# A change to a kernel

A Trainium2 kernel in raw Bass. Each change is traced through the code before it is run; then its result is given, and at the end why.

## The inputs

From the reference program:

~~~python
kernel_name = 'mk_prb_d1_jaxref_r4_5bc7a8'
_drawn_inputs = setup_inputs
def setup_inputs(seed: int=0):
    np.random.seed(seed)
    _w = jnp.asarray
    def _L0_attn_setup():
        import jax, jax.numpy as jnp
        import numpy as np
        D_MODEL = 256
        N_HEADS = 16
        D_HEAD = D_MODEL // N_HEADS
        WIN = 64
        NEG_INF = -1e+30
        def _band_mask(nb: int):
            ti = jnp.arange(WIN)[:, None]
            tj = jnp.arange(2 * WIN)[None, :]
            base = (tj >= ti + 1) & (tj <= ti + WIN)
            first = base & (tj >= WIN)
            rest = jnp.broadcast_to(base, (nb - 1, WIN, 2 * WIN))
            return jnp.concatenate([first[None], rest], axis=0)
        key = jax.random.key(seed)
        k1, k2, k3 = jax.random.split(key, 3)
        B, L = (4, 1024)
        x = jax.random.normal(k1, (B, L, D_MODEL), dtype=jnp.float32)
        w_qkv = jax.random.normal(k2, (D_MODEL, 3 * D_MODEL), dtype=jnp.float32) * (1.0 / np.sqrt(D_MODEL))
        w_out = jax.random.normal(k3, (D_MODEL, D_MODEL), dtype=jnp.float32) * (1.0 / np.sqrt(D_MODEL))
        return {'x': x, 'w_qkv': w_qkv, 'w_out': w_out}
    _L0_attn_in = _L0_attn_setup()
    def _L0_ffn_setup():
        import jax, jax.numpy as jnp
        import numpy as np
        E = 8
        K = 2
        CAP_FACTOR = 1.0
        key = jax.random.key(seed)
        k0, k1, k2, k3 = jax.random.split(key, 4)
        B, S, M, H = (4, 512, 256, 1024)
        x = jax.random.normal(k0, (B, S, M), jnp.float32)
        wg = jax.random.normal(k1, (M, E), jnp.float32) * 0.02
        w1 = jax.random.normal(k2, (E, M, H), jnp.float32) * 0.02
        b1 = jnp.zeros((E, H), jnp.float32)
        w2 = jax.random.normal(k3, (E, H, M), jnp.float32) * 0.02
        b2 = jnp.zeros((E, M), jnp.float32)
        return {'x': x, 'wg': wg, 'w1': w1, 'b1': b1, 'w2': w2, 'b2': b2}
    _L0_ffn_in = _L0_ffn_setup()
    _d = {'L0_attn_x': _L0_attn_in['x'], 'L0_attn_w_qkv': _L0_attn_in['w_qkv'], 'L0_attn_w_out': _L0_attn_in['w_out'], 'L0_ffn_wg': _L0_ffn_in['wg'], 'L0_ffn_w1': _L0_ffn_in['w1'], 'L0_ffn_b1': _L0_ffn_in['b1'], 'L0_ffn_w2': _L0_ffn_in['w2'], 'L0_ffn_b2': _L0_ffn_in['b2']}
    _x0 = _d['L0_attn_x']
    _d['L0_attn_x'] = jax.random.normal(jax.random.fold_in(jax.random.key(seed), 1), (4, 1024, 256), dtype=_x0.dtype)
    del _x0
    return _d
def setup_inputs(seed=0):
    import zlib
    import numpy as np
    out = dict(_drawn_inputs(seed))
    spreads = {'L0_ffn_b1': (0.0, 0.1), 'L0_ffn_b2': (0.0, 0.1)}
    factors = {}
    for name, (base, spread) in spreads.items():
        noise = np.random.default_rng([zlib.crc32(name.encode()), seed]).standard_normal(out[name].shape)
        drawn = base * np.exp(spread * noise) if base else spread * noise
        out[name] = jnp.asarray(drawn.astype(out[name].dtype))
    for name, factor in factors.items():
        out[name] = (out[name] * factor).astype(out[name].dtype)
    return out
~~~

## The kernel

This version passes the check below. Parts that the changes do not touch are left out, as marked.

~~~python
import concourse.bass as bass
from concourse import mybir
from contextlib import ExitStack
fp32 = mybir.dt.float32
fp32r = mybir.dt.float32r
bf16 = mybir.dt.bfloat16
u32 = mybir.dt.uint32
i32 = mybir.dt.int32
ALU = mybir.AluOpType
ACT = mybir.ActivationFunctionType
AX = mybir.AxisListType
P = 128
B, L, D = 4, 1024, 256
N = B * L
KD = D // P
NT = N // P
E, K, H = 8, 2, 1024
CAP = K * N // E
HC = H // P
ST = CAP // P
HALF = CAP // 2
NH, DH, WIN = 16, 16, 64
# ... lines 23 to 28 left out
def alone(eng, sem, value):
    eng.wait_ge(sem, value)
    eng.sem_inc(Mem.passed, 1)
def split_products(pe, out, pairs, n_start=True, n_stop=True):
    last, n = None, 3 * len(pairs)
# ... lines 34 to 39 left out
def norm_phase(nc, m, x, xn_dram, wg, b1, w_qkv, w_out, w1):
    G, C = 4, 4
    TURNS = NT // (G * C)
    ctx = ExitStack()
    with ctx:
        sb = lambda n, s, d: ctx.enter_context(nc.sbuf_tensor(n, s, d))
        sem = lambda n: ctx.enter_context(nc.semaphore(n))
        ps = lambda n: ctx.enter_context(nc.psum_tensor(n, [P, 512], fp32))
        each = lambda n: [sem(f"{n}{c}") for c in range(C)]
        xin = [sb(f"n_xin{c}", [P, TURNS * G, D], fp32) for c in range(C)]
        xnb = [sb(f"n_xn{c}", [P, TURNS * G, D], fp32) for c in range(C)]
        stats = sb("n_stats", [P, TURNS * C, G, 6], fp32)
        total, gap, spread, gap2, mean, var, std, rstd, shift = (
            sb(f"n_{n}", [P, TURNS * C, G], fp32)
            for n in ("total", "gap", "spread", "gap2", "mean", "var", "std", "rstd", "shift"))
        warm = sb("n_warm", [P, 512], bf16)
# ... lines 56 to 62 stand in the diff
        wgs = sb("n_wg", [P, KD, E], fp32)
        raw_b1 = sb("n_rawb1", [E * HC, P], fp32)
        psT = [ps(f"n_psT{i}") for i in range(4)]
        psL, psX, psB = ps("n_psL"), ps("n_psX"), ps("n_psB")
        x_in = [sem(f"n_x_in{i}") for i in range(TURNS * C)]
        norm_done, xn_out = each("n_norm_done"), sem("n_xn_out")
        wg_in, w_in, weights_in, warm_set = sem("n_wg_in"), sem("n_w_in"), sem("n_weights_in"), sem("n_warm_set")
# ... lines 70 to 75 stand in the diff
        xv = x.rearrange("b (t p) d -> p (b t) d", p=P)
        xnv = xn_dram.rearrange("(t p) d -> p t d", p=P)
        block = ctx.enter_context(nc.Block())
        TD = KD * C
        def normalise(eng, n, tiles):
            i, c = n // C, n % C
            for j in tiles:
                eng.tensor_scalar(xnb[c][:, i * G + j, :], xin[c][:, i * G + j, :], mean[:, n, j:j + 1], rstd[:, n, j:j + 1],
                                  ALU.subtract, ALU.mult).then_inc(norm_done[c], 1)
        @block.sync
        def _(sp):
            for i in range(TURNS):
                for c in range(C):
                    t = (i * C + c) * G
                    sp.dma_start(xin[c][:, i * G:(i + 1) * G, :], xv[:, t:t + G, :]).then_inc(x_in[i * C + c], 16)
            sp.dma_start(m.raw_qkv[:, :, :], w_qkv.rearrange("(k p) n -> p k n", p=P)).then_inc(weights_in, 16)
            sp.dma_start(m.raw_out[:, :, :], w_out.rearrange("(k p) n -> p k n", p=P)).then_inc(weights_in, 16)
            sp.dma_start(m.raw1[:, :, :], w1[0].rearrange("(k p) h -> p k h", p=P)).then_inc(weights_in, 16)
# ... lines 94 to 98 left out
            sp.wait_ge(weights_in, 48)
            sp.wait_ge(xn_out, 16 * TURNS * C)
        @block.gpsimd
        def _(pool):
            pool.memset(m.eye[:, :], 0.0).then_inc(made, 1)
# ... lines 104 to 113 stand in the diff
                pool.wait_ge(made, n)
                for first in range(2):
                    for s in range(2):
                        part = m.mask[s * WIN:(s + 1) * WIN, first, :]
                        pool.affine_select(out=part, in_=part, compare_op=ALU.is_ge, fill=NEG,
                                           base=-1 if sign == 1 else WIN, pattern=[[sign, 2 * WIN]],
                                           channel_multiplier=-sign).then_inc(made, 1)
# ... lines 121 to 126 stand in the diff
                ins.then_inc(chain, 1)
                dve.wait_ge(chain, value)
            def statistics(n):
                dve.wait_ge(x_in[n], 16)
                for j in range(G):
                    ins = dve.bn_stats(stats[:, n, j, :], xin[n % C][:, n // C * G + j, :])
                return ins
            def variances(q, ins):
                pair = slice(2 * q, 2 * q + 2)
# ... lines 136 to 145 left out
            def finish(q):
                pair = slice(2 * q, 2 * q + 2)
                dve.wait_ge(std_done, q + 1)
                dve.reciprocal(rstd[:, pair, :], std[:, pair, :]).then_inc(recip_done, 1)
                dve.wait_ge(recip_done, q + 1)
# ... lines 151 to 157 stand in the diff
            for q in range(PAIRS):
                statistics(2 * q)
                if q:
                    finish(q - 1)
                variances(q, statistics(2 * q + 1))
            finish(PAIRS - 1)
            dve.wait_ge(consts, 3)
# ... lines 165 to 170 stand in the diff
        def _(act):
            act.dma_start(wgs[:, :, :], wg.rearrange("(k p) e -> p k e", p=P)).then_inc(wg_in, 16)
            act.dma_start(raw_b1[:, :], b1.rearrange("e (c p) -> (e c) p", p=P)).then_inc(w_in, 16)
            act.sem_inc(xT_done, 4)
            act.sem_inc(lT_copied, 1)
            act.sem_inc(l_copied, 1)
            act.wait_ge(consts, 3)
            act.activation(warm_out[:, :], eps[:, :], ACT.Sqrt)
            def roots(q):
                pair = slice(2 * q, 2 * q + 2)
                act.wait_ge(var_done, q + 1)
                act.activation(std[:, pair, :], var[:, pair, :], ACT.Sqrt, bias=eps[:, 0:1]).then_inc(std_done, 1)
            def scaled(q):
                act.wait_ge(rstd_done, q + 1)
# ... lines 185 to 191 stand in the diff
                act.wait_ge(lT_done, i + 2)
                act.activation(lT[:, :], psL[:, :], ACT.Copy).then_inc(lT_copied, 1)
            def logits_in(i):
                act.wait_ge(l_done, i + 1)
                act.activation(m.logits[:, i * C * G:(i + 1) * C * G, :].rearrange("p (c j) e -> p j c e", c=C),
                               psX[:, :].rearrange("p (j c r) -> p j c r", j=G, c=C)[:, :, :, 0:E],
                               ACT.Copy).then_inc(l_copied, 1)
            roots(0)
            for n in range(TURNS * C):
# ... lines 201 to 210 stand in the diff
                if c == 1 and i:
                    logits_in(i - 1)
            logits_out(TURNS - 1)
            logits_in(TURNS - 1)
        @block.tensor
        def _(pe):
# ... lines 217 to 221 left out
            pe.wait_ge(consts, 3)
            pe.wait_ge(wg_in, 16)
            for i in range(TURNS):
                for c in range(C):
                    pe.wait_ge(norm_done[c], G * (i + 1))
                    pe.wait_ge(xT_done, i * TD + KD * (c + 1))
# ... lines 228 to 232 left out
                pe.wait_ge(xT_done, 4 + (i + 1) * TD)
# ... lines 234 to 245 left out
            pe.transpose(psB[:, 0:E * HC], raw_b1[:, :], m.eye[0:E * HC, 0:E * HC]).then_inc(b1_t, 1)
def route_phase(nc, m, xn_dram, w2, b2):
    C = K * NT
    ctx = ExitStack()
    with ctx:
        sb = lambda n, s, d: ctx.enter_context(nc.sbuf_tensor(n, s, d))
        sem = lambda n: ctx.enter_context(nc.semaphore(n))
# ... lines 253 to 288 stand in the diff
        sh_done = sem("r_sh_done")
        ex_done = sem("r_ex_done")
        oh_done = sem("r_oh_done")
# ... lines 292 to 307 stand in the diff
            sp.wait_ge(late_in, 16 * (1 + E))
            sp.wait_ge(item_free, 2 * 2 + UT)
            sp.dma_start(m.vs0[0:WIN, 1:UT, :], m.va0[WIN:P, 0:UT - 1, :]).then_inc(m.shift_in, 16)
# ... lines 311 to 353 stand in the diff
                                             psA[n % 2][:, :].rearrange("p (n t) -> p n t", t=WIN),
                                             ACT.Copy, scale=m.parity[:, s:s + 1])
                else:
                    ins = act.activation(m.k0[:, n // 2, WIN:WIN + UL], psA[n % 2][:, :], ACT.Copy)
                ins.then_inc(item_free, 1)
            for g in range(C // R):
# ... lines 360 to 383 stand in the diff
                w = slice(n % 2 * D + n // 2 * P, n % 2 * D + (n // 2 + 1) * P)
                split_products(pe, psA[n % 2][:, :],
                               [(m.wqkv_h[:, k, w], m.wqkv_l[:, k, w], xTh[:, k, :], xTl[:, k, :])
                                for k in range(KD)]).then_inc(item_done, 1)
            pe.matmul(tab_ps[:, 0:2 * E * ST], zeros[:, :], zeros[:, :], start=True, stop=False)
            for g in range(C // R):
                pe.wait_ge(item_free, 4 + g - 1)
                tile, vc = slice(g * P, (g + 1) * P), slice(2 * D, 3 * D)
                split_products(pe, psA[g % 2][:, 0:D],
                               [(xTh[:, k, tile], xTl[:, k, tile], m.wqkv_h[:, k, vc], m.wqkv_l[:, k, vc])
                                for k in range(KD)]).then_inc(item_done, 1)
# ... lines 395 to 400 left out
            pe.matmul(tab_ps[:, 0:2 * E * ST], zeros[:, :], zeros[:, :], start=False, stop=True).then_inc(tab_done, 1)
        @block.vector
        def _(dve):
            count = [0]
            def link(ins):
                count[0] += 1
                ins.then_inc(chain, 1)
# ... lines 408 to 470 stand in the diff
                                          ALU.mult, ALU.add))
def moe_phase(nc, m, xn_dram, w1, w2, y_dram):
    YR, FR = len(m.y_out), 4
    ctx = ExitStack()
    with ctx:
        sb = lambda n, s, d: ctx.enter_context(nc.sbuf_tensor(n, s, d))
        sem = lambda n: ctx.enter_context(nc.semaphore(n))
        ps = lambda n: ctx.enter_context(nc.psum_tensor(n, [P, 512], fp32))
        raw1, raw2, w1h, w1l = m.raw1, m.raw2, m.w1h, m.w1l
# ... lines 480 to 489 left out
        raw1_in, raw2_in, xnr_in = sem("m_raw1_in"), sem("m_raw2_in"), sem("m_xnr_in")
# ... lines 491 to 513 left out
        def _(sp):
# ... lines 515 to 533 left out
        def _(pool):
# ... lines 535 to 560 left out
        def _(act):
# ... lines 562 to 564 left out
            def x_high(e, groups):
# ... lines 566 to 588 left out
        def _(dve):
# ... lines 590 to 593 left out
            def x_low(e, groups):
# ... lines 595 to 626 left out
        def _(pe):
# ... lines 628 to 640 left out
            def body(e, last):
# ... lines 642 to 656 left out
                for s in range(ST):
# ... lines 658 to 660 left out
                    pe.wait_ge(yb_done, e * ST + s + 1)
# ... lines 662 to 667 left out
def attention_phase(nc, m, x, xn_dram, y_dram, out):
    UT = L // 2 // P
    UL = UT * P
    UB = UL // WIN
# ... lines 672 to 678 stand in the diff
        [("o", t) for t in range(UT)] + [("v", t) for t in range(UT)]
    NI = len(ITEMS)
    O_FIRST = 2 + 2 * KD
    PRO = NI - UT
    PARTS = {"x": UT, "q": 3 * KD, "k": 3 * KD, "o": 3 * KD, "v": 3 * KD}
# ... lines 684 to 687 left out
    for i, (kind, _) in enumerate(ITEMS):
# ... lines 689 to 694 left out
    PR, PTR, YG = 8, 8, 4
    GRP = 4
    ctx = ExitStack()
    with ctx:
        sb = lambda n, s, d: ctx.enter_context(nc.sbuf_tensor(n, s, d))
        sem = lambda n: ctx.enter_context(nc.semaphore(n))
        ps = lambda n: ctx.enter_context(nc.psum_tensor(n, [P, 512], fp32))
        two = lambda n: [sem(f"{n}{i}") for i in range(2)]
        xnr = m.xnr
        xTh, xTl = sb("a_xTh", [P, KD, UL], fp32r), sb("a_xTl", [P, KD, UL], fp32r)
        qz = [m.q0, sb("a_q1", [P, 2, UB, 2, WIN], fp32)]
        kT = [m.k0, sb("a_k1", [P, 2, WIN + UL], fp32)]
# ... lines 707 to 711 left out
        sums = sb("a_sums", [P, PR, BLK], fp32)
        rsum = sb("a_rsum", [P, PR, BLK], fp32)
# ... lines 714 to 720 left out
        psA = [ps("a_psA0"), ps("a_psA1")]
        psS = [ps(f"a_psS{i}") for i in range(3)]
        bank_of = (0, 1, 0, 2)
        psP = [ps("a_psP0"), ps("a_psP1")]
        psO = ps("a_psO")
        xn_in = sem("a_xn_in")
# ... lines 727 to 732 stand in the diff
        pv_done = sem("a_pv_done")
        o_even, o_free, o_high, o_low = (sem(f"a_o_{n}") for n in ("even", "free", "high", "low"))
        res_in, res_out = two("a_res_in"), two("a_res_out")
# ... lines 736 to 742 left out
        BS, HB = 2 * STEPS, NI
# ... lines 744 to 774 left out
        def _(sp):
            sp.sem_inc(xn_in, 32)
            sp.sem_inc(shift_in, 16)
            sp.dma_start(res[0][:, :, :], xv[:, 0:UT, :]).then_inc(res_in[0], 16)
            sp.dma_start(res[1][:, :, :], xv[:, UT:2 * UT, :]).then_inc(res_in[1], 16)
            def shifts(u):
                sp.dma_start(vs[u][0:WIN, 0:1, :], va[1 - u][WIN:P, UT - 1:UT, :]).then_inc(shift_in, 16)
                sp.dma_start(vs[u][0:WIN, 1:UT, :], va[u][WIN:P, 0:UT - 1, :]).then_inc(shift_in, 16)
                sp.dma_start(vs[u][WIN:P, :, :], va[u][0:WIN, :, :]).then_inc(shift_in, 16)
            def store(b, u, i, first, last):
                for j in (i - 1, i):
                    alone(sp, item_free[j % 2], count(b, u, j, first, last) + 1)
                sp.dma_start(ov[:, bass.ds(b * 2 * UT + (u - 1) * UT, UT), :], res[1 - u][:, :, :])\
                    .then_inc(res_out[1 - u], 16)
# ... lines 789 to 794 stand in the diff
                            .then_inc(xn_in, 16)
                    if not (first and u == 0):
                        store(b, u, O_FIRST + UT - 1, first, last)
                        if not end:
                            alone(sp, res_out[1 - u], 16 * (b + u))
                            sp.dma_start(res[1 - u][:, :, :], xv[:, bass.ds(b * 2 * UT + (u + 1) * UT, UT), :])\
# ... lines 801 to 805 left out
            def tail(b):
                for j in (NI - 2, NI - 1):
                    sp.wait_ge(item_free[j % 2], count(b, 1, j, False, True) + 1)
                sp.dma_start(ov[:, (UNITS - 1) * UT:UNITS * UT, :], res[1][:, :, :]).then_inc(res_out[1], 16)
# ... lines 810 to 813 left out
        def _(pool):
            slots = m.slots[:, :].rearrange("p (k t) -> p k t", k=K)
# ... lines 816 to 839 left out
        def _(act):
            def read_item(kind, j, u, n, bank):
# ... lines 842 to 846 left out
                elif kind == "q":
                    for s in range(2):
                        ins = act.activation(qz[u][:, j, :, s, :], psA[bank][:, :].rearrange("p (n t) -> p n t", n=UB),
# ... lines 850 to 856 left out
            def steps(b, ts, first, last):
                for t in ts:
# ... lines 859 to 867 left out
                    if g is not None and g % GRP == GRP - 1:
                        act.wait_ge(o_free, b * (BS // GRP) + g // GRP + 1)
                        act.activation(o_cols(oTh, g), of[:, g // GRP % 2, :, :], ACT.Copy).then_inc(o_high, 1)
                    for i, u, kind, j in ended(lagged(t, LAG_I, first), first, last):
                        if kind == "v" and j == 0:
                            act.wait_ge(shift_in, 48 * (b * 2 + u + 1))
                            if not (first and u == 0):
                                act.wait_ge(pv_done, (b * 2 + u) * (STEPS // GRP))
                        read_item(kind, j, (1 - u) % 2, count(b, u, i, first, last), i % 2)
                    if t < BS:
                        r = t % PR
                        for j in range(BLK):
                            act.wait_ge(max_done, (b * BS + t) * BLK + j + 1)
                            e = pr[:, r, j, :]
                            act.activation(e, e, ACT.Exp, scale=-1.0, bias=nmax[:, r, j:j + 1],
                                           accum_out=sums[:, r, j:j + 1]).then_inc(exp_done, 1)
            batches(act, lambda b, first, last: steps(b, range(BS), first, last),
                    lambda b: steps(b, range(BS, BS + LAG_O + 1), False, True))
        @block.vector
        def _(dve):
            def read_item(kind, j, u, n, bank, xh_count):
                if kind == "x":
                    dve.wait_ge(x_high, xh_count)
# ... lines 891 to 897 stand in the diff
                for t in ts:
                    if t < BS:
                        r = t % PR
                        if not (first and t < PR):
                            dve.wait_ge(t_done[t % 2], b * STEPS + (t - PR) // 2 + 1)
                        alone(dve, s_done, b * BS + t + 1)
                        for j in range(BLK):
                            band = 1 if t < STEPS and t // GRP % 2 == 0 and j == 0 else 0
                            dve.tensor_tensor_reduce(
                                out=pr[:, r, j, :], in0=psS[bank_of[t % 4]][:, j * P:(j + 1) * P],
# ... lines 908 to 916 stand in the diff
                        if not (first and g < PTR):
                            dve.wait_ge(pv_done, b * (BS // GRP) + (g - PTR) // GRP + 1)
                        dve.tensor_copy(pT[:, g % PTR, :, :].rearrange("p c q -> p (c q)"), psP[g % 2][:, :])\
# ... lines 920 to 927 left out
                    if g is not None and g < BS and g % 2 == 0:
# ... lines 929 to 931 left out
                        if i == 0:
                            dve.wait_ge(res_in[u], 16 * (b + (g // STEPS + 2) // 2))
                        dve.wait_ge(yg_in[i % YG], 16 * (ub * (K * UT // YG) + i // YG + 1))
                        if k == 1:
                            dve.wait_ge(acc, ub * K * UT + i)
# ... lines 937 to 961 left out
        def _(pe):
            def product(kind, j, u, n, bank, xn_count, o_count, parts):
# ... lines 964 to 974 left out
                for part in parts:
# ... lines 976 to 983 left out
                    xT = lambda low: xTl if low else xTh
# ... lines 985 to 992 left out
                if parts[-1] == PARTS[kind] - 1:
                    last.then_inc(item_done[bank], 1)
            for i in range(2):
                pe.sem_inc(item_done[i], PRO // 2)
            def scores(b, t, first):
                u, s = t // STEPS % 2, t % STEPS
                if s == 0:
# ... lines 1000 to 1005 stand in the diff
                for j in range(BLK):
                    blk = half * BLK + j
                    for i in range(2):
                        c = (s + i) % GRP
                        rows = slice(32 * c, 32 * c + 32)
                        ins = pe.matmul(psS[bank_of[(t + i) % 4]][:, j * P:(j + 1) * P],
                                        qz[u][rows, mt, blk, :, :].rearrange("p s t -> p (s t)"),
                                        kT[u][rows, mt, blk * WIN:blk * WIN + 2 * WIN], start=True, stop=True)
                        if j == BLK - 1:
                            ins.then_inc(s_done, 1)
            def steps(b, ts, first, last):
                for t in ts:
                    g = lagged(t, LAG_T, first)
                    if g is not None and g < BS:
                        pe.wait_ge(norm_done, (b * BS + g + 1) * BLK)
                        if not (first and g < 2):
                            pe.wait_ge(pT_done[g % 2], b * STEPS + g // 2)
                        for j in range(BLK):
                            ins = pe.transpose(psP[g % 2][:, j * P:(j + 1) * P], pr[:, g % PR, j, :], m.eye[:, :])
                        ins.then_inc(t_done[g % 2], 1)
                    g = lagged(t, LAG_V, first)
                    if g is not None and g < BS and g % GRP == GRP - 1:
# ... lines 1028 to 1035 left out
                        for j in range(BLK):
                            blk = half * BLK + j
                            v = (va if blk % 2 else vs)[g // STEPS % 2]
                            for c in range(GRP):
                                heads = slice(mt * P + 32 * c, mt * P + 32 * (c + 1))
                                ins = pe.matmul(psO[32 * c:32 * (c + 1), j * P:(j + 1) * P],
# ... lines 1042 to 1059 left out
def build(nc, x, w_qkv, w_out, wg, w1, b1, w2, b2, out):
    ctx = ExitStack()
    with ctx:
        sb = lambda n, s, d: ctx.enter_context(nc.sbuf_tensor(n, s, d))
        xn_dram = nc.dram_tensor("xn_scratch", (N, D), fp32, kind="Internal").ap()
# ... lines 1065 to 1067 left out
        m.eye = sb("eye", [P, P], fp32)
        m.mask = sb("mask", [P, 2, 2 * WIN], fp32)
        m.logits = sb("logits", [P, NT, E], fp32)
        m.wqkv_h, m.wqkv_l = sb("wqkv_h", [P, KD, 3 * D], fp32r), sb("wqkv_l", [P, KD, 3 * D], fp32r)
        m.wout_h, m.wout_l = sb("wout_h", [P, KD, D], fp32r), sb("wout_l", [P, KD, D], fp32r)
        m.gates = sb("gates", [P, K * NT], fp32)
        m.slots = sb("slots", [P, K * NT], u32)
        m.token_of = sb("token_of", [P, E * ST], u32)
        m.yb = sb("y", [P, 4, D], fp32)
        m.y_out = [ctx.enter_context(nc.semaphore(f"y_out{i}")) for i in range(4)]
        tiles, tokens = L // 2 // P, L // 2
        m.xnr, m.va0, m.vs0 = (sb(n, [P, tiles, D], fp32) for n in ("xnr", "va0", "vs0"))
# ... lines 1080 to 1082 left out
        m.shift_in = ctx.enter_context(nc.semaphore("shift_in"))
        with ExitStack() as inner:
            m.b1T = inner.enter_context(nc.sbuf_tensor("b1T", [P, E * HC], fp32))
            m.b2b = inner.enter_context(nc.sbuf_tensor("b2b", [P, E, D], fp32))
            m.raw1 = inner.enter_context(nc.sbuf_tensor("raw1", [P, KD, H], fp32))
            m.raw2 = inner.enter_context(nc.sbuf_tensor("raw2", [P, HC, D], fp32))
            m.w1h = inner.enter_context(nc.sbuf_tensor("w1h", [P, KD, H], fp32r))
# ... lines 1090 to 1095 stand in the diff
            moe_phase(nc, m, xn_dram, w1, w2, y_dram)
        attention_phase(nc, m, x, xn_dram, y_dram, out)
_INS = ['L0_attn_x', 'L0_attn_w_qkv', 'L0_attn_w_out', 'L0_ffn_wg', 'L0_ffn_w1', 'L0_ffn_b1', 'L0_ffn_w2',
# ... lines 1099 to 1114 left out
~~~

## The check

Each version is built for the chip and then run in the instruction-level simulator with its race detector on. The run must end, and the outputs must be finite and agree with the reference within bounds. A version can fail by a data race, a semaphore race, a deadlock, NaN or inf, wrong values, a read of memory that it has not written, or a refusal by the build. The simulator fills memory that was never written with NaN and refuses most reads of bytes that still belong to an earlier tile.

## Change 1, to the kernel above

~~~diff
--- before.py
+++ after.py
@@ -56,7 +56,9 @@
         warm_out = sb("n_warm_out", [P, 1], fp32)
         WARM = 20
         PAIRS = TURNS * C // 2
-        ON_DVE, ON_ACT, ON_POOL = ((0,), (0, 1)), ((1, 2), (2,)), (3,)
+        ON_DVE = [((0,), (0, 1))] * (PAIRS - 1) + [((0, 1, 2), (0, 1, 2))]
+        ON_ACT = [((1, 2), (2,))] * (PAIRS - 1) + [((), (3,))]
+        ON_POOL = [((3,), (3,))] * (PAIRS - 1) + [((3,), ())]
         eps = sb("n_eps", [P, 1], fp32)
         xT = sb("n_xT", [P, C, KD, G * P], fp32)
         lT = sb("n_lT", [P, G * P], fp32)
@@ -70,6 +72,7 @@
         consts, made, chain = sem("n_consts"), sem("n_made"), sem("n_chain")
         var_done, std_done, rstd_done = sem("n_var_done"), sem("n_std_done"), sem("n_rstd_done")
         recip_done = sem("n_recip_done")
+        x0_high, x0_low, w_high = sem("n_x0_high"), sem("n_x0_low"), sem("n_w_high")
         t_done, xT_done = sem("n_t_done"), sem("n_xT_done")
         lT_done, lT_copied, l_done, l_copied = sem("n_lT_done"), sem("n_lT_copied"), sem("n_l_done"), sem("n_l_copied")
         b1_t = sem("n_b1_t")
@@ -104,10 +107,6 @@
             pool.wait_ge(made, 1)
             pool.affine_select(out=m.eye[:, :], in_=m.eye[:, :], compare_op=ALU.not_equal, fill=1.0,
                                base=0, pattern=[[-1, P]], channel_multiplier=1).then_inc(consts, 1)
-            for q in range(PAIRS):
-                pool.wait_ge(rstd_done, q + 1)
-                for n in (2 * q, 2 * q + 1):
-                    normalise(pool, n, ON_POOL)
             pool.memset(m.mask[:, :, :], 0.0).then_inc(made, 1)
             n = 2
             for sign in (1, -1):
@@ -121,6 +120,24 @@
                         n += 1
             pool.wait_ge(made, n)
             pool.memset(m.mask[:, 1, 0:WIN], NEG)
+            for q in range(PAIRS):
+                pool.wait_ge(rstd_done, q + 1)
+                for h in range(2):
+                    normalise(pool, 2 * q + h, ON_POOL[q][h])
+                if q == 0:
+                    pool.wait_ge(xT_done, 4 + KD)
+                    pool.tensor_copy(m.xTh0[:, :, :], xT[:, 0, :, :]).then_inc(x0_high, 1)
+                elif q == 1:
+                    pool.wait_ge(x0_high, 1)
+                    for k in range(KD):
+                        ins = pool.tensor_tensor(m.xTl0[:, k, :], xT[:, 0, k, :], m.xTh0[:, k, :].bitcast(fp32),
+                                                 ALU.subtract)
+                    ins.then_inc(x0_low, 1)
+                elif q == 2:
+                    pool.wait_ge(weights_in, 48)
+                    pool.tensor_copy(m.wqkv_h[:, :, :], m.raw_qkv[:, :, :]).then_inc(w_high, 1)
+                    pool.tensor_copy(m.wout_h[:, :, :], m.raw_out[:, :, :]).then_inc(w_high, 1)
+            pool.tensor_copy(m.w1h[:, :, :], m.raw1[:, :, :]).then_inc(w_high, 1)
         @block.vector
         def _(dve):
             def link(ins, value):
@@ -151,7 +168,7 @@
                 dve.scalar_tensor_tensor(shift[:, pair, :], mean[:, pair, :], -1.0, rstd[:, pair, :], ALU.mult, ALU.mult)\
                     .then_inc(rstd_done, 1)
                 for h in range(2):
-                    normalise(dve, 2 * q + h, ON_DVE[h])
+                    normalise(dve, 2 * q + h, ON_DVE[q][h])
             dve.memset(warm[:, :], 0.0).then_inc(warm_set, 1)
             dve.memset(eps[:, :], EPS).then_inc(consts, 1)
             dve.memset(psL[:, :], 0.0).then_inc(consts, 1)
@@ -165,6 +182,10 @@
             for s in range(2):
                 dve.tensor_reduce(m.parity[:, s:s + 1],
                                   m.eye[:, :].rearrange("p (g s d) -> p s g d", s=2, d=DH)[:, s], AX.XY, ALU.add)
+            for n, (low, raw, high_part) in enumerate([(m.wqkv_l, m.raw_qkv, m.wqkv_h), (m.wout_l, m.raw_out, m.wout_h),
+                                                       (m.w1l, m.raw1, m.w1h)]):
+                dve.wait_ge(w_high, n + 1)
+                dve.tensor_tensor(low[:, :, :], raw[:, :, :], high_part[:, :, :].bitcast(fp32), ALU.subtract)
             dve.wait_ge(b1_t, 1)
             dve.tensor_copy(m.b1T[:, :], psB[:, 0:E * HC])
         @block.scalar
@@ -185,7 +206,7 @@
                 for h in range(2):
                     n = 2 * q + h
                     i, c = n // C, n % C
-                    for j in ON_ACT[h]:
+                    for j in ON_ACT[q][h]:
                         act.activation(xnb[c][:, i * G + j, :], xin[c][:, i * G + j, :], ACT.Identity,
                                        scale=rstd[:, n, j:j + 1], bias=shift[:, n, j:j + 1]).then_inc(norm_done[c], 1)
             def logits_out(i):
@@ -201,10 +222,12 @@
                 i, c = n // C, n % C
                 if n % 2 == 0:
                     scaled(n // 2)
-                elif n + 1 < TURNS * C:
-                    roots(n // 2 + 1)
                 if c == 0 and i:
                     logits_out(i - 1)
+                if n % 2 == (0 if c == 0 and i else 1) and n + 2 - n % 2 < TURNS * C:
+                    roots(n // 2 + 1)
+                if n == C:
+                    act.wait_ge(x0_low, 1)
                 for k in range(KD):
                     act.wait_ge(t_done, (i + 1) * TD + c * KD + k + 1)
                     act.activation(xT[:, c, k, :], psT[c % 2 * 2 + k][:, :], ACT.Copy).then_inc(xT_done, 1)
@@ -253,36 +276,32 @@
         ps = lambda n: ctx.enter_context(nc.psum_tensor(n, [P, 512], fp32))
         t8 = lambda n: sb(n, [P, NT, E], fp32)
         tc = lambda n, d=fp32: sb(n, [P, C], d)
-        shifted, ex, score, tmp, tmp2 = t8("r_sh"), t8("r_ex"), t8("r_sc"), t8("r_t"), t8("r_t2")
-        red = sb("r_red", [P, NT], fp32)
+        shifted, ex, rest, tmp, tmp2 = t8("r_sh"), t8("r_ex"), t8("r_rest"), t8("r_t"), t8("r_t2")
+        warm = sb("r_warm", [P, 1], fp32)
+        top, second, den = (sb(f"r_{n}", [P, NT], fp32) for n in ("top", "second", "den"))
+        eid8 = sb("r_eid8", [P, K, NT], fp32)
         topv = sb("r_topv", [P, K, NT], fp32)
-        den = sb("r_den", [P, NT], fp32)
-        OH = sb("r_OH", [P, E, C], fp32)
-        OHb = sb("r_OHb", [P, E, C], bf16)
-        cum = sb("r_cum", [P, E, C], fp32)
-        pos8 = sb("r_pos8", [P, E, C], fp32)
-        ones_c = tc("r_ones")
-        eid, pos, valid, kept, slotf, dslot = tc("r_eid"), tc("r_pos"), tc("r_valid"), tc("r_kept"), tc("r_slotf"), tc("r_ds")
-        dint, aint, bint = tc("r_di", i32), tc("r_ai", i32), tc("r_bi", i32)
-        af, bf = tc("r_af", bf16), tc("r_bf", bf16)
+        OHb = sb("r_OHb", [P, C, E], bf16)
+        cum = sb("r_cum", [P, C, E], fp32)
+        pos8 = sb("r_pos8", [P, C, E], fp32)
+        keep = tc("r_keep")
+        pos, valid, kept, over, base = tc("r_pos"), tc("r_valid"), tc("r_kept"), tc("r_over"), tc("r_base")
+        dint, abint, abf = tc("r_di", i32), sb("r_abi", [P, 2, C], i32), sb("r_abf", [P, 2, C], fp32)
         tri = sb("r_tri", [P, P], bf16)
         ones = sb("r_onesb", [P, P], bf16)
         zeros = sb("r_zeros", [P, P], bf16)
-        iota_e = sb("r_iota_e", [P, E], fp32)
         iota_e8 = sb("r_iota_e8", [P, E], fp32)
         iota_p = sb("r_iota_p", [P, 1], fp32)
-        iota_t = sb("r_iota_t", [P, K, NT], bf16)
         iota_b = sb("r_iota_b", [P, P], bf16)
-        R = 16
+        R, PT = 16, 6
         ohB = sb("r_ohB", [P, 2, R, P], bf16)
         ohA = sb("r_ohA", [P, 2, R, E * ST], bf16)
         ohV = sb("r_ohV", [P, 2, R, 2, E * ST], bf16)
         tabp = sb("r_tabp", [P, E * ST], fp32)
         pre_ps, tot_ps, tab_ps = ps("r_pre"), ps("r_tot"), ps("r_tab")
         UT, UL = L // 2 // P, L // 2
-        xTh, xTl = sb("r_xTh", [P, KD, UL], fp32r), sb("r_xTl", [P, KD, UL], fp32r)
+        xTh, xTl = m.xTh0, m.xTl0
         psA = [ps(f"r_psA{i}") for i in range(2)]
-        xnr_in, x_high, x_low = sem("r_xnr_in"), sem("r_x_high"), sem("r_x_low")
         item_done, item_free = sem("r_item_done"), sem("r_item_free")
         consts = sem("r_consts")
         chain = sem("r_chain")
@@ -292,16 +311,14 @@
         sums_done = sem("r_sums")
         hot_a, hot_b, hot_tile, hot_place = (sem(f"r_hot_{n}") for n in ("a", "b", "tile", "place"))
         late_in = sem("r_late_in")
-        high, split = sem("r_high"), sem("r_split")
         hot_used = sem("r_hot_used")
         tab_done = sem("r_tab_done")
         block = ctx.enter_context(nc.Block())
+        CONSTS = 7
         assert C // R == UT
         wide = lambda t, g, n: t[:, g * R:(g + 1) * R].unsqueeze(2).broadcast_to([P, R, n])
-        to_split = [(m.raw_qkv, m.wqkv_h, m.wqkv_l), (m.raw_out, m.wout_h, m.wout_l), (m.raw1, m.w1h, m.w1l)]
         @block.sync
         def _(sp):
-            sp.dma_start(m.xnr[:, :, :], xn_dram.rearrange("(t p) d -> p t d", p=P)[:, 0:UT, :]).then_inc(xnr_in, 16)
             sp.dma_start(m.raw2[:, :, :], w2[0].rearrange("(c p) d -> p c d", p=P)).then_inc(late_in, 16)
             for e in range(E):
                 sp.dma_start(m.b2b[:, e, :], b2[e:e + 1, :].broadcast_to([P, D])).then_inc(late_in, 16)
@@ -311,43 +328,34 @@
             sp.dma_start(m.vs0[WIN:P, :, :], m.va0[0:WIN, :, :]).then_inc(m.shift_in, 16)
         @block.gpsimd
         def _(pool):
+            it = dict(allow_small_or_imprecise_dtypes=True)
+            pool.iota(iota_e8[:, :], pattern=[[1, E]], base=-E, channel_multiplier=0, **it).then_inc(consts, 1)
+            pool.iota(iota_p[:, :], pattern=[[1, 1]], base=0, channel_multiplier=1, **it).then_inc(consts, 1)
+            pool.memset(zeros[:, :], 0.0).then_inc(consts, 1)
+            pool.memset(ones[:, :], 1.0).then_inc(consts, 1)
+            pool.wait_ge(consts, 4)
+            pool.affine_select(out=tri[:, :], in_=zeros[:, :], compare_op=ALU.is_gt, fill=-1.0, base=0,
+                               pattern=[[1, P]], channel_multiplier=-1).then_inc(consts, 1)
+            pool.memset(keep[:, :], 1.0).then_inc(consts, 1)
+            pool.iota(iota_b[:, :], pattern=[[1, P]], base=0, channel_multiplier=0, **it).then_inc(consts, 1)
             pool.memset(m.k0[:, :, 0:WIN], 0.0)
             pool.memset(m.vs0[0:WIN, 0, :], 0.0)
-            pool.memset(zeros[:, :], 0.0).then_inc(consts, 1)
-            pool.memset(ones[:, :], 1.0).then_inc(consts, 1)
-            pool.memset(ones_c[:, :], 1.0).then_inc(consts, 1)
-            pool.wait_ge(consts, 3)
-            pool.affine_select(out=tri[:, :], in_=ones[:, :], compare_op=ALU.is_gt, fill=0.0, base=0,
-                               pattern=[[1, P]], channel_multiplier=-1).then_inc(consts, 1)
-            it = dict(allow_small_or_imprecise_dtypes=True)
-            pool.iota(iota_e[:, :], pattern=[[1, E]], base=0, channel_multiplier=0, **it).then_inc(consts, 1)
-            pool.iota(iota_e8[:, :], pattern=[[1, E]], base=-E, channel_multiplier=0, **it).then_inc(consts, 1)
-            pool.iota(iota_p[:, :], pattern=[[1, 1]], base=0, channel_multiplier=1, **it).then_inc(consts, 1)
-            pool.iota(iota_t[:, :, :], pattern=[[0, K], [1, NT]], base=0, channel_multiplier=0, **it).then_inc(consts, 1)
-            pool.iota(iota_b[:, :], pattern=[[1, P]], base=0, channel_multiplier=0, **it).then_inc(consts, 1)
-            for i, (raw, high_part, low_part) in enumerate(to_split):
-                pool.wait_ge(high, i + 1)
-                pool.tensor_tensor(low_part[:, :, :], raw[:, :, :], high_part[:, :, :].bitcast(fp32), ALU.subtract)\
-                    .then_inc(split, 1)
             for g in range(C // R):
                 pool.wait_ge(hot_a, g + 1)
                 if g >= 2:
                     pool.wait_ge(hot_used, g - 1)
-                pool.tensor_tensor(ohV[:, g % 2, :, 0, :], ohA[:, g % 2, :, :],
-                                   wide(iota_t[:, :, :].rearrange("p k t -> p (k t)"), g, E * ST), ALU.mult)\
-                    .then_inc(hot_tile, 1)
+                for r in range(PT):
+                    ins = pool.tensor_scalar(ohV[:, g % 2, r, 0, :], ohA[:, g % 2, r, :], float((g * R + r) % NT), 0.0,
+                                             ALU.mult, ALU.add)
+                ins.then_inc(hot_tile, 1)
         @block.scalar
         def _(act):
+            act.wait_ge(consts, 2)
+            act.activation(warm[:, :], iota_p[:, :], ACT.Exp, scale=0.0)
             act.wait_ge(sh_done, 1)
             act.activation(ex[:, :, :], shifted[:, :, :], ACT.Exp).then_inc(ex_done, 1)
-            for i, (raw, high_part, _) in enumerate(to_split):
-                act.activation(high_part[:, :, :], raw[:, :, :], ACT.Copy).then_inc(high, 1)
-                if i == 0:
-                    for k in range(KD):
-                        act.wait_ge(item_done, k + 1)
-                        act.activation(xTh[:, k, :], psA[k][:, :], ACT.Copy).then_inc(x_high, 1)
             for n in range(4):
-                act.wait_ge(item_done, KD + n + 1)
+                act.wait_ge(item_done, n + 1)
                 if n % 2 == 0:
                     for s in range(2):
                         ins = act.activation(m.q0[:, n // 2, :, s, :],
@@ -360,24 +368,19 @@
                 act.wait_ge(hot_a, g + 1)
                 if g >= 2:
                     act.wait_ge(hot_used, g - 1)
+                for r in range(PT, R):
+                    act.activation(ohV[:, g % 2, r, 0, :], ohA[:, g % 2, r, :], ACT.Copy, scale=float((g * R + r) % NT))
                 act.activation(ohV[:, g % 2, :, 1, :], ohA[:, g % 2, :, :], ACT.Copy, scale=iota_p[:, 0:1])\
                     .then_inc(hot_place, 1)
-                act.wait_ge(item_done, KD + 4 + g + 1)
+                act.wait_ge(item_done, 4 + g + 1)
                 act.activation(m.va0[:, g, :], psA[g % 2][:, 0:D], ACT.Copy).then_inc(item_free, 1)
         @block.tensor
         def _(pe):
-            pe.wait_ge(xnr_in, 16)
-            for k in range(KD):
-                for t in range(UT):
-                    last = pe.transpose(psA[k][:, t * P:(t + 1) * P], m.xnr[:, t, k * P:(k + 1) * P], m.eye[:, :])
-                last.then_inc(item_done, 1)
-            pe.wait_ge(consts, 9)
+            pe.wait_ge(consts, CONSTS)
             pe.wait_ge(oh_done, 1)
-            flat = OHb[:, :, :].rearrange("p e c -> p (e c)")
+            flat = OHb[:, :, :].rearrange("p c e -> p (c e)")
             pe.matmul(pre_ps[:, :], tri[:, :], flat, start=True, stop=True)
             pe.matmul(tot_ps[:, :], ones[:, :], flat, start=True, stop=True).then_inc(sums_done, 1)
-            pe.wait_ge(x_low, KD)
-            pe.wait_ge(split, 1)
             for n in range(4):
                 if n >= 2:
                     pe.wait_ge(item_free, n - 1)
@@ -408,63 +411,56 @@
                 dve.wait_ge(chain, count[0])
             tokb = lambda t: t.unsqueeze(2).broadcast_to([P, NT, E])
             expb = lambda t: t.unsqueeze(1).broadcast_to([P, NT, E])
-            link(dve.tensor_reduce(red[:, :], m.logits[:, :, :], AX.X, ALU.max))
-            dve.tensor_tensor(shifted[:, :, :], m.logits[:, :, :], tokb(red[:, :]), ALU.subtract).then_inc(sh_done, 1)
+            ids = expb(iota_e8[:, :])
+            hot = lambda k: OHb[:, k * NT:(k + 1) * NT, :]
+            link(dve.tensor_reduce(top[:, :], m.logits[:, :, :], AX.X, ALU.max))
+            ins = dve.tensor_tensor(shifted[:, :, :], m.logits[:, :, :], tokb(top[:, :]), ALU.subtract)
+            ins.then_inc(sh_done, 1)
+            dve.wait_ge(sh_done, 1)
+            dve.wait_ge(consts, 1)
+            link(dve.scalar_tensor_tensor(tmp[:, :, :], shifted[:, :, :], 0.0, ids, ALU.is_equal, ALU.mult))
+            link(dve.tensor_reduce(eid8[:, 0, :], tmp[:, :, :], AX.X, ALU.min))
+            link(dve.tensor_tensor(hot(0), ids, tokb(eid8[:, 0, :]), ALU.is_equal))
             dve.wait_ge(ex_done, 1)
-            link(dve.tensor_reduce(red[:, :], ex[:, :, :], AX.X, ALU.add))
-            link(dve.reciprocal(red[:, :], red[:, :]))
-            link(dve.tensor_tensor(score[:, :, :], ex[:, :, :], tokb(red[:, :]), ALU.mult))
-            dve.wait_ge(consts, 9)
-            for k in range(K):
-                link(dve.tensor_reduce(topv[:, k, :], score[:, :, :], AX.X, ALU.max))
-                link(dve.tensor_tensor(tmp[:, :, :], score[:, :, :], tokb(topv[:, k, :]), ALU.is_equal))
-                link(dve.tensor_tensor(tmp2[:, :, :], tmp[:, :, :], expb(iota_e8[:, :]), ALU.mult))
-                link(dve.tensor_reduce(red[:, :], tmp2[:, :, :], AX.X, ALU.min))
-                oh = OH[:, :, k * NT:(k + 1) * NT].rearrange("p e t -> p t e")
-                link(dve.tensor_tensor(oh, expb(iota_e8[:, :]), tokb(red[:, :]), ALU.is_equal))
-                if k == 0:
-                    link(dve.scalar_tensor_tensor(score[:, :, :], oh, -4.0, score[:, :, :], ALU.mult, ALU.add))
-            dve.tensor_copy(OHb[:, :, :], OH[:, :, :]).then_inc(oh_done, 1)
-            for k in range(KD):
-                dve.wait_ge(x_high, k + 1)
-                dve.tensor_tensor(xTl[:, k, :], psA[k][:, :], xTh[:, k, :].bitcast(fp32), ALU.subtract)\
-                    .then_inc(x_low, 1)
-            link(dve.tensor_tensor(den[:, :], topv[:, 0, :], topv[:, 1, :], ALU.add))
-            link(dve.reciprocal(den[:, :], den[:, :]))
-            link(dve.tensor_tensor(topv[:, :, :], topv[:, :, :], den[:, :].unsqueeze(1).broadcast_to([P, K, NT]),
-                                   ALU.mult))
-            link(dve.tensor_tensor(pos8[:, :, :], OH[:, :, :],
-                                   iota_e[:, :].unsqueeze(2).broadcast_to([P, E, C]), ALU.mult))
-            link(dve.tensor_reduce(eid[:, :], pos8[:, :, :].rearrange("p e c -> p c e"), AX.X, ALU.add))
+            link(dve.scalar_tensor_tensor(rest[:, :, :], hot(0), -4.0, ex[:, :, :], ALU.mult, ALU.add))
+            link(dve.tensor_reduce(second[:, :], rest[:, :, :], AX.X, ALU.max))
+            link(dve.tensor_tensor(tmp[:, :, :], rest[:, :, :], tokb(second[:, :]), ALU.is_equal))
+            link(dve.tensor_tensor(tmp2[:, :, :], tmp[:, :, :], ids, ALU.mult))
+            link(dve.tensor_reduce(eid8[:, 1, :], tmp2[:, :, :], AX.X, ALU.min))
+            dve.tensor_tensor(hot(1), ids, tokb(eid8[:, 1, :]), ALU.is_equal).then_inc(oh_done, 1)
+            link(dve.tensor_scalar(den[:, :], second[:, :], 1.0, None, ALU.add))
+            link(dve.reciprocal(topv[:, 0, :], den[:, :]))
+            link(dve.tensor_tensor(topv[:, 1, :], second[:, :], topv[:, 0, :], ALU.mult))
             dve.wait_ge(sums_done, 1)
-            tot = tot_ps[:, :].rearrange("p (e c) -> p e c", e=E)
+            flat = lambda t: t.rearrange("p c e -> p (c e)")
+            dve.wait_ge(consts, CONSTS)
+            tot = tot_ps[:, :].rearrange("p (c e) -> p c e", e=E)
             for e in range(E):
-                ins = dve.tensor_tensor_scan(cum[:, e, :], ones_c[:, :], tot[:, e, :], 0.0, ALU.mult, ALU.add)
+                ins = dve.tensor_tensor_scan(cum[:, :, e], keep[:, :], tot[:, :, e], 0.0, ALU.mult, ALU.add)
             link(ins)
-            link(dve.tensor_tensor(pos8[:, :, :], cum[:, :, :], tot, ALU.subtract))
-            link(dve.tensor_tensor(cum[:, :, :], pos8[:, :, :],
-                                   pre_ps[:, :].rearrange("p (e c) -> p e c", e=E), ALU.add))
-            link(dve.tensor_tensor(pos8[:, :, :], cum[:, :, :], OH[:, :, :], ALU.mult))
-            link(dve.tensor_reduce(pos[:, :], pos8[:, :, :].rearrange("p e c -> p c e"), AX.X, ALU.add))
-            link(dve.tensor_scalar(valid[:, :], pos[:, :], float(CAP), None, ALU.is_lt))
-            link(dve.tensor_tensor(m.gates[:, :], topv[:, :, :].rearrange("p k t -> p (k t)"), valid[:, :], ALU.mult))
-            link(dve.tensor_tensor(kept[:, :], pos[:, :], valid[:, :], ALU.mult))
-            link(dve.scalar_tensor_tensor(slotf[:, :], eid[:, :], float(CAP), kept[:, :], ALU.mult, ALU.add))
-            link(dve.tensor_copy(m.slots[:, :], slotf[:, :]))
-            link(dve.tensor_scalar(valid[:, :], valid[:, :], -2.0 * E * CAP, 2.0 * E * CAP, ALU.mult, ALU.add))
-            link(dve.tensor_tensor(dslot[:, :], slotf[:, :], valid[:, :], ALU.add))
-            link(dve.tensor_copy(dint[:, :], dslot[:, :]))
-            link(dve.tensor_single_scalar(aint[:, :], dint[:, :], 7, ALU.arith_shift_right))
-            link(dve.tensor_single_scalar(bint[:, :], dint[:, :], P - 1, ALU.bitwise_and))
-            link(dve.tensor_copy(af[:, :], aint[:, :]))
-            link(dve.tensor_copy(bf[:, :], bint[:, :]))
+            link(dve.tensor_tensor(flat(pos8[:, :, :]), flat(cum[:, :, :]), pre_ps[:, :], ALU.add))
+            link(dve.tensor_tensor(cum[:, :, :], pos8[:, :, :], OHb[:, :, :], ALU.mult))
+            link(dve.tensor_reduce(pos[:, :], cum[:, :, :], AX.X, ALU.add))
+            dve.tensor_scalar(over[:, :], pos[:, :], float(CAP), 2.0 * E * CAP, ALU.is_ge, ALU.mult)
+            link(dve.scalar_tensor_tensor(base[:, :], eid8[:, :, :].rearrange("p k t -> p (k t)"), float(CAP), pos[:, :],
+                                          ALU.mult, ALU.add))
+            link(dve.scalar_tensor_tensor(dint[:, :], base[:, :], float(E * CAP), over[:, :], ALU.add, ALU.add))
+            dve.tensor_single_scalar(abint[:, 0, :], dint[:, :], 7, ALU.arith_shift_right)
+            link(dve.tensor_single_scalar(abint[:, 1, :], dint[:, :], P - 1, ALU.bitwise_and))
+            link(dve.tensor_copy(abf[:, :, :], abint[:, :, :]))
             for g in range(C // R):
                 if g >= 2:
                     dve.wait_ge(hot_used, g - 1)
                 dve.tensor_tensor(ohA[:, g % 2, :, :], iota_b[:, 0:E * ST].unsqueeze(1).broadcast_to([P, R, E * ST]),
-                                  wide(af, g, E * ST), ALU.is_equal).then_inc(hot_a, 1)
+                                  wide(abf[:, 0, :], g, E * ST), ALU.is_equal).then_inc(hot_a, 1)
                 dve.tensor_tensor(ohB[:, g % 2, :, :], iota_b[:, :].unsqueeze(1).broadcast_to([P, R, P]),
-                                  wide(bf, g, P), ALU.is_equal).then_inc(hot_b, 1)
+                                  wide(abf[:, 1, :], g, P), ALU.is_equal).then_inc(hot_b, 1)
+            link(dve.tensor_scalar(valid[:, :], pos[:, :], float(CAP), None, ALU.is_lt))
+            dve.tensor_tensor(m.gates[:, :], topv[:, :, :].rearrange("p k t -> p (k t)"), valid[:, :], ALU.mult)
+            link(dve.tensor_tensor(kept[:, :], pos[:, :], valid[:, :], ALU.mult))
+            link(dve.scalar_tensor_tensor(base[:, :], eid8[:, :, :].rearrange("p k t -> p (k t)"), float(CAP), kept[:, :],
+                                          ALU.mult, ALU.add))
+            link(dve.tensor_scalar(m.slots[:, :], base[:, :], float(E * CAP), None, ALU.add))
             dve.wait_ge(tab_done, 1)
             link(dve.tensor_copy(tabp[:, :], tab_ps[:, E * ST:2 * E * ST]))
             link(dve.scalar_tensor_tensor(m.token_of[:, :], tab_ps[:, 0:E * ST], float(P), tabp[:, :],
@@ -672,7 +668,7 @@
     BLK = 4
     STEPS = NH // 2 * UB // BLK
     UNITS = B * 2
-    LAG_T, LAG_C, LAG_V, LAG_O = 3, 4, 5, 6
+    LAG_T, LAG_C, LAG_V, LAG_O = 4, 5, 6, 7
     LAG_I = 1
     LAG_Y = 5
     ITEMS = [("x", 0), ("x", 1), ("q", 0), ("k", 0), ("q", 1), ("k", 1)] + \
@@ -727,6 +723,7 @@
         item_done, item_free = two("a_item_done"), two("a_item_free")
         x_high = sem("a_x_high")
         shift_in = m.shift_in
+        halo_in = sem("a_halo_in")
         s_done = sem("a_s_done")
         max_done, exp_done, rsum_done, norm_done = (sem(f"a_{n}") for n in ("max", "exp", "rsum", "norm"))
         t_done, pT_done = two("a_t_done"), two("a_pT_done")
@@ -789,6 +786,10 @@
             def body(b, first, last):
                 for u in range(2):
                     end = last and u == 1
+                    if not end:
+                        if not (first and u == 0):
+                            alone(sp, s_done, (b * 2 + u) * STEPS)
+                        sp.dma_start(kT[1 - u][:, :, 0:WIN], kT[u][:, :, UL:UL + WIN]).then_inc(halo_in, 16)
                     if not last:
                         alone(sp, item_done[1], count(b, u, 1, first, last) + 1)
                         sp.dma_start(xnr[:, :, :], xnv[:, bass.ds(b * 2 * UT + (u + 2) * UT, UT), :])\
@@ -891,7 +892,6 @@
                     dve.tensor_tensor(xTl[:, j, :], psA[bank][:, :], xTh[:, j, :].bitcast(fp32), ALU.subtract)\
                         .then_inc(item_free[bank], 1)
                 elif kind == "k":
-                    dve.tensor_copy(kT[u][:, j, 0:WIN], kT[1 - u][:, j, UL:UL + WIN])
                     dve.wait_ge(item_done[bank], n + 1)
                     dve.tensor_copy(kT[u][:, j, WIN:WIN + UL], psA[bank][:, :]).then_inc(item_free[bank], 1)
             def steps(b, ts, first, last):
@@ -908,9 +908,10 @@
                                 in1=m.mask[:, band, :], scale=-(DH ** -0.5), scalar=BIG,
                                 op0=ALU.add, op1=ALU.min, accum_out=nmax[:, r, j:j + 1]).then_inc(max_done, 1)
                     g = lagged(t, 1, first)
-                    if g is not None and g < BS:
+                    if g is not None and g < BS and g % 2 == 1:
+                        pair = slice((g - 1) % PR, (g - 1) % PR + 2)
                         dve.wait_ge(exp_done, (b * BS + g + 1) * BLK)
-                        dve.reciprocal(rsum[:, g % PR, :], sums[:, g % PR, :]).then_inc(rsum_done, 1)
+                        dve.reciprocal(rsum[:, pair, :], sums[:, pair, :]).then_inc(rsum_done, 2)
                     g = lagged(t, LAG_C, first)
                     if g is not None and g < BS:
                         dve.wait_ge(t_done[g % 2], b * STEPS + g // 2 + 1)
@@ -1000,6 +1001,8 @@
                     for i in (O_FIRST - 2, O_FIRST - 1):
                         pe.wait_ge(item_free[i % 2], i // 2 + 1 if first and t == 0 else
                                    count(b, t // STEPS - 1, i, first, False) + 1)
+                    if not (first and t == 0):
+                        pe.wait_ge(halo_in, 16 * (b * 2 + t // STEPS))
                 if not (first and t == 0):
                     pe.wait_ge(max_done, (b * BS + t - 1) * BLK)
                 mt, half = s // (2 * GRP), s // GRP % 2
@@ -1090,6 +1093,8 @@
             m.w1l = inner.enter_context(nc.sbuf_tensor("w1l", [P, KD, H], fp32r))
             with ExitStack() as early:
                 m.raw_qkv = early.enter_context(nc.sbuf_tensor("raw_qkv", [P, KD, 3 * D], fp32))
+                m.xTh0 = early.enter_context(nc.sbuf_tensor("xTh0", [P, KD, L // 2], fp32r))
+                m.xTl0 = early.enter_context(nc.sbuf_tensor("xTl0", [P, KD, L // 2], fp32r))
                 m.raw_out = early.enter_context(nc.sbuf_tensor("raw_out", [P, KD, D], fp32))
                 norm_phase(nc, m, x, xn_dram, wg, b1, w_qkv, w_out, w1)
                 route_phase(nc, m, xn_dram, w2, b2)
~~~

### Trace

1. Hunks in order.
   - ON_DVE, ON_ACT and ON_POOL become per-pair lists.
   - Semaphores `x0_high`, `x0_low` and `w_high` are added.
   - Pool's normalising loop moves behind the mask and gains the `xTh0`/`xTl0` split and weight high parts.
   - DVE indexes `ON_DVE[q][h]` and gains three weight low parts.
   - ACT indexes `ON_ACT[q][h]`, gets a new condition for `roots`, and waits on `x0_low` at `n == C`.
   - Route: buffers are renamed and turned to `[P, C, E]`, and constants, one-hot, position and slot arithmetic are rewritten. The xnr load and its transposes go, and `ohV` work is split between Pool and ACT.
   - Attention: lags grow by one, `halo_in` and its DMA replace a DVE copy, and the reciprocal runs per pair.
   - Build: `xTh0` and `xTl0` are allocated in `early`.

2. Sizes: NT = 32, G = C = 4, so TURNS = 2, there are 8 groups n = 0..7, and PAIRS = 4. KD = 2 and TD = 8.

3. Is every tile normalised once? Pairs 0 to 2, h=0: DVE 0, ACT 1,2, Pool 3. h=1: DVE 0,1, ACT 2, Pool 3. Pair 3, h=0: DVE 0,1,2, Pool 3. h=1: DVE 0,1,2, ACT 3. Each group has four tiles, so `norm_done[c]` reaches 4 and then 8, as `pe.wait_ge(norm_done[c], G * (i + 1))` expects. Closed.

4. Does the moved Pool loop hold up the mask or `consts`? The eye's `affine_select` still raises `consts` before it, and the mask waits only on `made`, which Pool raises itself. Closed.

5. Are the bytes for `xTh0` right? `xT_done` is preset to 4. ACT's two copies for n=0 raise it to 6, which is `4 + KD`. Pool then reads `xT[:, 0]`. ACT's overwrite at n=4 stands behind `act.wait_ge(x0_low, 1)`, and Pool raises that after its subtraction at q=1. Pool at q=1 needs `rstd_done` 2, which needs `roots(1)`, issued at n=1. No cycle appears, and the read is protected.

6. Are the weight splits ordered? Pool waits `weights_in` 48, the full count of three DMAs, and raises `w_high` 1, 2, 3. DVE waits n+1 before each subtraction. Pool does not wait on DVE's tail. Closed.

7. How often does `roots` run? The removed form was `elif n + 1 < TURNS * C`, on odd n: n=1 gives `roots(1)`, n=3 gives `roots(2)`, n=5 gives `roots(3)`. The new line is `if n % 2 == (0 if c == 0 and i else 1) and n + 2 - n % 2 < TURNS * C: roots(n // 2 + 1)`.
   - n=0: i=0, needs odd, no.
   - n=1: 2 < 8, `roots(1)`.
   - n=2: no.
   - n=3: 4 < 8, `roots(2)`.
   - n=4: c=0, i=1, needs 0 and has 0; 6 < 8, `roots(3)`.
   - n=5: c=1, so the wanted remainder is 1 and matches; 5+2-1 = 6 < 8, `roots(5 // 2 + 1)` = `roots(3)` again.
   - n=6: no.
   - n=7: 8 is not below 8.

   So `std[:, 6:8, :]` is written twice, and `std_done` ends at 5.

8. Is the second write ordered against the reader? DVE's `finish(3)` does `dve.wait_ge(std_done, q + 1)`, that is 4, and then `dve.reciprocal(rstd[:, pair, :], std[:, pair, :])`. The first `roots(3)`, at n=4, already satisfies 4. The second waits only `var_done` 4, raised before DVE reaches `finish(3)`. Between the two, ACT waits `x0_low` and `t_done` for n=4. `x0_low` comes from Pool's q=1. Those `t_done` values follow PE's wait on `norm_done[0]` of 8, which covers groups 0 and 4. Group 4 is normalised in DVE's `finish(2)`, ahead of `finish(3)`. `logits_out(0)` concerns turn 0 only.

9. Could a later wait carry the order? ACT's first wait on `rstd_done` of 4 is `scaled(3)` at n=6, after the second write. Nothing on ACT before n=5's `roots(3)` depends on the reciprocal of pair 3, and that reciprocal does not wait for the fifth `std_done`. ACT's write and DVE's read of the same SBUF bytes have no semaphore path in either direction. The Trainium skill's overview says engines run in parallel, synchronise only through semaphores, and that unsynchronised access to the same memory is a real hazard. That the rewritten values are equal removes a numerical difference but adds no order.

10. Does the fifth increment confuse a wait? All `std_done` increments come from ACT in order and waits go up to 4. No deadlock follows.

11. Route arithmetic: ids run -8..-1. `tri` is -1 where t ≤ p, so `pre_ps` is minus the count from t onward; added to the inclusive scan this gives the exclusive position. `eid8*CAP + pos + E*CAP` restores the slot, and `over` pushes dropped ones past `iota_b`. `CONSTS` = 7 matches seven increments. The removed transposes are served by `xTh0` from the earlier phase.

12. Attention: the reciprocal on odd g adds 2 per pair, keeping `rsum_done` totals at even boundaries; Pool's matching wait is left out. The halo DMA waits for the earlier unit's scores through `s_done`, and PE waits `halo_in` before the next unit; at u=0 of the first trip it reads `m.k0`, filled in the route phase. Some item_free waits that would order later halo reads are left out.

13. Weighing: the repeated `roots(3)` is fixed by the printed loop, met in the first phase, and present on every schedule as an unordered pair. Numbers would stay right, so neither wrong values nor NaN is expected ahead of it. The forecast is a data race on `std` between ACT's second square root and DVE's reciprocal of the last pair.

Verdict before the run: it fails with a data race (chance of passing: 10 in 100).

### Result

The version failed with a data race.

~~~text
RaceCondition: Single-core race (core 0)
WRITE(n_std) without proper synchronization with prior op READ(n_std) which is DVE instruction #75, but this WRITE is only synchronized with DVE instructions through #74.
Prior Instruction I-240 : DVE Reciprocal wait:S[n_std_done]>=4 out=[dt.float32@n_rstd_set+24:[[32, 128], [1, 8]]] in=[dt.float32@n_std_set+24:[[32, 128], [1, 8]]]  update:S[n_recip_done]++1
Current Instruction I-313 : ACT Activation wait:S[n_var_done]>=4 out=[dt.float32@n_std_set+24:[[32, 128], [1, 8]]] in=[dt.float32@n_var_set+24:[[32, 128], [1, 8]], dt.float32@n_eps_set:[[1, 128], [1, 1]], 1, 0] func=ActivationFunctionType.Sqrt  update:S[n_std_done]++1
~~~

## Trying a fix

Steps 7 to 9 found this. I-240 is DVE's `finish(3)` reciprocal, which reads `n_std` after `std_done` 4; I-313 is ACT's repeated `roots(3)` at n=5, after `var_done` 4, ordered only through DVE #74 when the read is #75. The repeat must go; n=4 keeps its call.

~~~diff
--- before.py
+++ after.py
@@ -225,5 +225,5 @@
                 if c == 0 and i:
                     logits_out(i - 1)
-                if n % 2 == (0 if c == 0 and i else 1) and n + 2 - n % 2 < TURNS * C:
+                if n % 2 == (0 if c < 2 and i else 1) and n + 2 - n % 2 < TURNS * C:
                     roots(n // 2 + 1)
                 if n == C:
~~~

With `c < 2`, n=4 still calls `roots(3)`, while n=5 wants remainder 0 and has 1. The calls at n=1 and n=3 stay, and n=7 fails the bound, so each pair is rooted once and `std_done` ends at 4, the highest count waited for. No wait or space is added. The remaining risk is a fault this race hid in the rewritten route phase or in the `halo_in` ordering, where some `item_free` waits are left out. Chance of passing: 77 in 100.

The patched version passed the check.

The pass confirms that dropping the repeated `roots(3)` clears the race, and that nothing behind it stops the check; the patched version was not run on a chip. The patch cures the fault: the unordered write no longer exists, no wait is added, and the call at n=4 that the change moved forward stays. It gives up nothing of the change. Calling it at n=5 instead, as before the change, would give up that earlier place.

## Why change 1 failed

The deciding rule, from the message, is that a write must be synchronised with a prior read of the same bytes. Before change 1 the branch `elif n + 1 < TURNS * C` ran on odd n only, so each pair after `roots(0)` was issued once and no second write could meet DVE's reciprocal.

On a chip the accesses are equally unordered, but the code has both writes compute the same roots from the same `var`. Whether a read during such a rewrite is harmed is not run.

The trace in hindsight. The forecast of the trace was right. Step 7 decided it by running the loop, and steps 8 and 9 showed that no wait on ACT stands between the reciprocal and the second write. The fifth `std_done` count in step 7 also holds: `roots(0)` plus four calls.

Step 12 leans on left-out lines for Pool's `rsum_done` wait and some `item_free` waits. The patched version leaves the route and attention lines as they were, so its pass settles those doubts for the simulator only.

To carry over. When a change moves a per-pair call to a different loop trip by a parity condition, list every trip that fires and the index it passes: a pair issued twice rewrites a buffer whose reader was already released by the first increment, and it races with that reader unless a wait orders the second write after the read.
